# A change to a kernel

A Trainium2 kernel in Tile. Each change is traced through the code before it is run; then its result is given, and at the end why.

## The kernel

This version passes the check below. Parts that the changes do not touch are left out, as marked.

~~~python
from contextlib import ExitStack
import concourse.bass as bass
import concourse.tile as tile
from concourse import mybir
from concourse._compat import with_exitstack
from concourse.masks import make_causal_mask, make_identity
F32 = mybir.dt.float32
AF = mybir.ActivationFunctionType
ALU = mybir.AluOpType
AX = mybir.AxisListType
PSUM = bass.MemoryType.PSUM
P = 128
B, S, D = 4, 512, 512
H, DH = 16, 128
NE, F, NSH = 8, 352, 2
NC = D // P
NTB = S // P
GH = 4
NG = H // GH
HW = S // 2
QT = S // H
FCH = [(0, 128), (128, 128), (256, 96)]
FS = NSH * F
SCH = [(i * P, min(P, FS - i * P)) for i in range(-(-FS // P))]
EW = 2 * NC * F + len(FCH) * D
SW = 2 * NC * FS + len(SCH) * D
EGU = 2 * NC * F
TOPK = 2
CAP = B * S
NT = TOPK * B * S // P + NE - 1
NFILL = 15
NROW = NE * CAP + (NE - 1) * P
I32 = mybir.dt.int32
MASKED = -3.0e38
EPS = 1e-5
SA, CA, GA, SB, CB, GB = range(6)
# ... lines 37 to 55 left out
):
    nc = tc.nc
    qscale = DH**-0.5
    ENG = mybir.EngineType
    const = ctx.enter_context(tc.tile_pool(name="const", bufs=1))
    psum = ctx.enter_context(tc.tile_pool(name="psum", bufs=2, space=PSUM))
    small = ctx.enter_context(tc.tile_pool(name="small", bufs=4))
    work = ctx.enter_context(tc.tile_pool(name="work", bufs=2))
    banks = ExitStack()
    attention = True
    psum2 = banks.enter_context(tc.tile_pool(name="psum2", bufs=1, space=PSUM))
    def bank(tag, name):
        if tag in ("ps", "pt"):
            return psum.tile([P, 512], F32, tag=tag, name=name)
        bufs = {"w": 3, "po": 1}.get(tag) if attention else 2
        return psum2.tile([P, 512], F32, tag=tag, bufs=bufs, name=name)
    ident = const.tile([P, P], F32, name="ident")
    make_identity(nc, ident)
    cmask = const.tile([P, P], F32, name="cmask")
    make_causal_mask(nc, cmask, mask_val=MASKED)
    ones = const.tile([P, P], F32, name="ones")
    nc.gpsimd.memset(ones, 1.0)
    before = const.tile([P, P], F32, name="before")
    nc.gpsimd.affine_select(
        out=before,
        in_=ones,
        compare_op=ALU.is_gt,
        fill=0.0,
        base=0,
        pattern=[[1, P]],
        channel_multiplier=-1,
    )
    rank = const.tile([P, NE], F32, name="rank")
    slot0 = const.tile([P, NE], F32, name="slot0")
    full = const.tile([P, B * NTB], F32, name="full")
    ltri = const.tile([P, NE, NE], F32, name="ltri")
    tileno = const.tile([P, NT], F32, name="tileno")
# ... lines 93 to 101 left out
    nothing = const.tile([P, P], F32, name="nothing")
    nc.gpsimd.memset(nothing, 0.0)
    dram = ctx.enter_context(tc.tile_pool(name="dram", bufs=1, space=bass.MemoryType.DRAM))
    xs = dram.tile([NROW, D], F32, name="xs")
    ys = dram.tile([NT * P, D], F32, name="ys")
    cT = const.tile([P, NC, B], F32, name="cT")
    nc.sync.dma_start(out=cT, in_=cond)
    bqT = const.tile([P, H], F32, name="bqT")
    bkT = const.tile([P, H], F32, name="bkT")
    bvT = const.tile([P, H], F32, name="bvT")
    gwT = const.tile([P, NC, NE], F32, name="gwT")
    mod = const.tile([P, 2, NC, B], F32, name="mod")
    hots = [const.tile([P, B * NTB, NE], F32, name=f"hots_{k}") for k in range(TOPK)]
    cw = [const.tile([P, B * NTB], F32, name=f"cw_{k}") for k in range(TOPK)]
    slots = [const.tile([P, B * NTB], I32, name=f"slots_{k}") for k in range(TOPK)]
    at = const.tile([P, B * NTB, NE], F32, name="at")
    seen = const.tile([P, B * NTB + 1, NE], F32, name="seen")
    nc.gpsimd.memset(seen[:, 0, :], 0.0)
    xr = dram.tile([B - 1, P, NTB * D], F32, name="xr")
    h2 = dram.tile([B, P, NC * S], F32, name="h2")
    xres = {}
    mod_rows = dram.tile([6, B, D], F32, name="mod_rows")
    cs = small.tile([P, NC, B], F32, tag="cs", bufs=1, name="cs")
    nc.scalar.activation(cs, cT, AF.Silu)
    def load_wmod(pool, tag, sec):
        wm = pool.tile([P, NC, D], F32, tag=tag, bufs=2 if tag == "kT" else 1, name=f"wm_{sec}")
        nc.sync.dma_start(
            out=wm,
            in_=wmod[:, sec * D : (sec + 1) * D].rearrange("(c p) n -> p c n", p=P),
        )
        return wm
    def modulate(sec, wm):
        pm = bank("ps", f"pm_{sec}")[:B, :]
        for c in range(NC):
            nc.tensor.matmul(
                pm, lhsT=cs[:, c, :], rhs=wm[:, c, :], start=(c == 0), stop=(c == NC - 1)
            )
        row = work.tile([B, D], F32, tag="gy", name=f"row_{sec}")
        if sec in (CA, CB):
            nc.vector.tensor_scalar_add(row, pm, 1.0)
        elif sec in (SA, SB):
            nc.vector.tensor_copy(row, pm)
        else:
            sgn = work.tile([B, D], F32, tag="gy", name=f"sgn_{sec}")
            nc.vector.tensor_scalar(sgn, pm, 0.0, 2.0, op0=ALU.is_ge, op1=ALU.mult)
            nc.vector.tensor_scalar_mul(row, pm, -1.0)
            nc.vector.tensor_max(row, row, pm)
            nc.vector.tensor_scalar_max(row, row, 0.25)
            nc.vector.tensor_scalar_add(sgn, sgn, -1.0)
            nc.vector.tensor_mul(row, row, sgn)
        if sec in (SA, CA):
            pt = bank("pt", f"pmt_{sec}")
            for c in range(NC):
                nc.tensor.transpose(
                    pt[:, c * B : (c + 1) * B], row[:, c * P : (c + 1) * P], ident[:B, :B]
                )
            nc.vector.tensor_copy(
                mod[:, sec].rearrange("p c b -> p (c b)"), pt[:, : NC * B]
            )
        else:
            nc.sync.dma_start(out=mod_rows[sec], in_=row)
    def spread(dst, sec, b=None):
        if b is None:
            src = mod_rows[sec].unsqueeze(0).to_broadcast([P, B, D])
        else:
            src = mod_rows[sec, b : b + 1, :].to_broadcast([P, D])
        nc.sync.dma_start(out=dst, in_=src)
    right = ExitStack()
    left = ExitStack()
    h2s = {}
    def normed(b, n):
        if n == 1:
            src = xh = late["first"]
        else:
            src = xres[b]
            xh = work.tile([P, NTB, D], F32, tag="xh", bufs=1, name=f"xh_{n}_{b}")
            rows = [
                work.tile([P, D], F32, tag=f"rows{k}", bufs=1, name=f"rows{k}_{b}")
                for k in range(2)
            ]
            spread(rows[0], CB, b)
            spread(rows[1], SB, b)
        mv = small.tile([P, NTB, 2], F32, tag="mv", name=f"mv_{n}_{b}")
        for t in range(NTB):
            st = small.tile([P, 6], F32, tag="st", name=f"st_{n}_{b}_{t}")
            nc.vector.bn_stats(st, src[:, t, :])
            nc.vector.bn_aggr(mv[:, t, :], st)
            if t == 1:
                yield
        rstd = small.tile([P, NTB], F32, tag="rstd", name=f"rstd_{n}_{b}")
        nc.vector.tensor_scalar_add(rstd, mv[:, :, 1], EPS)
        nc.vector.reciprocal(rstd, rstd)
        nc.scalar.activation(rstd, rstd, AF.Sqrt)
        yield
        for t in range(NTB):
            nc.vector.tensor_scalar(
                xh[:, t, :],
                src[:, t, :],
                mv[:, t, 0:1],
                rstd[:, t : t + 1],
                op0=ALU.subtract,
                op1=ALU.mult,
            )
            if n == 2:
                nc.vector.tensor_mul(xh[:, t, :], xh[:, t, :], rows[0])
                nc.gpsimd.tensor_add(xh[:, t, :], xh[:, t, :], rows[1])
            if t == 1:
                yield
        late[b] = xh
    def turned_block(b, n, xh, c):
        pt = bank("pt", f"pln_{n}_{b}_{c}")
        for t in range(NTB):
            nc.tensor.transpose(
                pt[:, t * P : (t + 1) * P], xh[:, t, c * P : (c + 1) * P], ident
            )
        return pt
    def turn(b, c, xh, dst):
        pt = turned_block(b, 1, xh, c)
        kh, c2 = divmod(c, 2)
        dst = dst[:, 2 * kh : 2 * kh + 2, c2, :]
        pt = pt.rearrange("p (s w) -> p s w", s=2)
        scale, shift = mod[:, CA, c, b : b + 1], mod[:, SA, c, b : b + 1]
        if c2 == 0:
            nc.scalar.activation(dst, pt, AF.Identity, bias=shift, scale=scale)
        else:
            nc.vector.tensor_scalar(
                dst, pt, scale, shift, op0=ALU.mult, op1=ALU.add
            )
    def bc(a):
        return a.unsqueeze(2).to_broadcast([P, NTB, NE])
    def route(b, xh):
        def t8(tag):
            return small.tile([P, NTB, NE], F32, tag=tag, bufs=2, name=f"{tag}_{b}")
        def t1(tag):
            return small.tile([P, NTB], F32, tag=tag, bufs=2, name=f"{tag}_{b}")
        sc, red = t8("sc"), t1("red")
        hTs = {}
        def logits(c):
            pl = bank("w" if attention else "po", f"prt_{b}_{c}")[:, : NTB * NE]
            for t in range(NTB):
                nc.tensor.matmul(
# ... lines 243 to 249 left out
            if c == 0:
                nc.vector.tensor_copy(sc, pl)
            else:
                nc.vector.tensor_add(sc, sc, pl)
        for c in range(NC):
            pt = turned_block(b, 2, xh, c)
            if b + 1 < B:
                hTs[c] = work.tile([P, S], F32, tag="gy", name=f"hT_{b}_{c}")
            else:
                hTs[c] = h2s[b][:, c, :]
            nc.scalar.copy(hTs[c], pt)
            if b + 1 < B:
                nc.sync.dma_start(out=h2[b, :, c * S : (c + 1) * S], in_=hTs[c])
            if c > 0:
                logits(c - 1)
            yield
        logits(NC - 1)
        nc.vector.tensor_reduce(red, sc, AX.X, ALU.max)
        nc.vector.tensor_tensor(sc, sc, bc(red), ALU.subtract)
        nc.scalar.activation(sc, sc, AF.Exp)
        nc.vector.tensor_reduce(red, sc, AX.X, ALU.add)
        nc.vector.reciprocal(red, red)
        nc.vector.tensor_tensor(sc, sc, bc(red), ALU.mult)
        blks = slice(b * NTB, (b + 1) * NTB)
        def top(k):
            best, first = t1(f"m{k}"), t1(f"f{k}")
            hot = hots[k][:, blks, :]
            nc.vector.tensor_reduce(best, sc, AX.X, ALU.max)
            nc.vector.tensor_tensor(hot, sc, bc(best), ALU.is_equal)
            nc.vector.tensor_tensor(
                hot, hot, rank.unsqueeze(1).to_broadcast([P, NTB, NE]), ALU.mult
            )
            nc.vector.tensor_reduce(first, hot, AX.X, ALU.max)
            nc.vector.tensor_tensor(hot, hot, bc(first), ALU.is_equal)
            return best, hot
        m1, hot1 = top(0)
        nc.vector.scalar_tensor_tensor(
            sc, hot1, -2.0, sc, op0=ALU.mult, op1=ALU.add
        )
        m2, hot2 = top(1)
        den = t1("den")
        nc.vector.tensor_add(den, m1, m2)
        nc.vector.tensor_scalar_add(den, den, 1e-20)
# ... lines 293 to 295 left out
        yield
        hit = t8("hit")
        nc.vector.tensor_add(hit, hot1, hot2)
        for t in range(NTB):
            k = b * NTB + t
            nc.vector.tensor_add(seen[:, k + 1, :], seen[:, k, :], hit[:, t, :])
        pr = bank("pt", f"prk_{b}")[:, : NTB * NE]
        nc.tensor.matmul(
            pr, lhsT=before, rhs=hit.rearrange("p t e -> p (t e)"), start=True, stop=False
        )
        nc.tensor.matmul(
            pr,
            lhsT=ones,
# ... lines 309 to 312 left out
        nc.vector.tensor_tensor(
            at[:, blks, :],
            pr.rearrange("p (t e) -> p t e", e=NE),
            slot0.unsqueeze(1).to_broadcast([P, NTB, NE]),
            ALU.add,
        )
        for k, hot in ((0, hot1), (1, hot2)):
            mine, slot = t8("mine"), t1("slot")
            nc.vector.tensor_mul(mine, hot, at[:, blks, :])
            nc.vector.tensor_reduce(slot, mine, AX.X, ALU.add)
            nc.vector.tensor_copy(slots[k][:, blks], slot)
            for t in range(NTB):
                sent = nc.gpsimd.indirect_dma_start(
# ... lines 326 to 328 left out
                    ),
                    in_=xh[:, t, :],
                    in_offset=None,
                )
# ... lines 333 to 335 left out
    def plan_tiles(shp):
        def t(tag, *dims, dt=F32):
            return shp.tile([P, *dims], dt, tag=tag, name=tag)
        def over(a, n):
            return a.unsqueeze(1).to_broadcast([P, n, a.shape[1]])
        def each(a, n):
            return a.unsqueeze(2).to_broadcast([P, a.shape[1], n])
        pn = bank("pt", "pn")[:, :NE]
        nc.tensor.matmul(pn, lhsT=ones, rhs=seen[:, B * NTB, :], start=True, stop=True)
        count = t("count", NE)
        nc.vector.tensor_copy(count, pn)
        begun = t("begun", NE, B * NTB)
        nc.vector.tensor_tensor(
            begun, each(count, B * NTB), over(full, NE), ALU.is_gt
        )
        tiles = t("tiles", NE)
        nc.vector.tensor_reduce(tiles, begun, AX.X, ALU.add)
        upto = t("upto", NE, NE)
        nc.vector.tensor_tensor(upto, ltri, over(tiles, NE), ALU.mult)
        ends = t("ends", NE)
        nc.vector.tensor_reduce(ends, upto, AX.X, ALU.add)
        past = t("past", NT, NE)
        nc.vector.tensor_tensor(past, each(tileno, NE), over(ends, NT), ALU.is_ge)
        which = t("which", NT)
        nc.vector.tensor_reduce(which, past, AX.X, ALU.add)
        nc.vector.tensor_scalar_min(which, which, float(NE - 1))
        expert_of = t("expert_of", NT, dt=I32)
        nc.vector.tensor_copy(expert_of, which)
        step = t("step", NE)
        nc.vector.tensor_scalar(
            step, tiles, float(-P), float(CAP), op0=ALU.mult, op1=ALU.add
        )
        nc.vector.tensor_tensor(past, past, over(step, NT), ALU.mult)
        nc.vector.tensor_reduce(which, past, AX.X, ALU.add)
        nc.vector.scalar_tensor_tensor(
            which, tileno, float(P), which, op0=ALU.mult, op1=ALU.add
        )
        row_of = t("row_of", NT, dt=I32)
        nc.vector.tensor_copy(row_of, which)
        move = t("move", NE)
        nc.vector.tensor_sub(move, ends, tiles)
        nc.vector.scalar_tensor_tensor(
            move, move, float(P), slot0, op0=ALU.mult, op1=ALU.subtract
        )
        nc.vector.tensor_add(at, at, over(move, B * NTB))
        rows = []
        for k in range(TOPK):
            mine, row, found = t("mine", B * NTB, NE), t("row", B * NTB), t(f"rows{k}", B * NTB, dt=I32)
            nc.vector.tensor_mul(mine, hots[k], at)
            nc.vector.tensor_reduce(row, mine, AX.X, ALU.add)
            nc.vector.tensor_copy(found, row)
            rows.append(found)
        return expert_of, row_of, rows
    PROD = [(0, 0), (1, 2), (6, 3), (3, 6), (4, 1), (5, 5), (2, 4)]
    def sums_of_a(eng, w):
        eng.tensor_add(w[:, 4], w[:, 2], w[:, 3])
        eng.tensor_sub(w[:, 2], w[:, 0], w[:, 2])
        eng.tensor_sub(w[:, 5], w[:, 4], w[:, 0])
        eng.tensor_sub(w[:, 6], w[:, 1], w[:, 5])
    def sums_of_b(eng, w):
        eng.tensor_sub(w[:, 4], w[:, 3], w[:, 1])
        eng.tensor_sub(w[:, 1], w[:, 1], w[:, 0])
        eng.tensor_sub(w[:, 5], w[:, 3], w[:, 1])
        eng.tensor_sub(w[:, 6], w[:, 5], w[:, 2])
    att = left.enter_context(tc.tile_pool(name="att", bufs=2))
    wts = right.enter_context(tc.tile_pool(name="wts", bufs=2, side="right"))
    def seven(name, n, mm, take):
        def product(k):
            w = bank("w", f"w{k}_{name}")[:, :n]
            mm(k - 1, w)
            return w
        def tmp(k):
            return att.tile(
                [P, n], F32, tag=f"{k}_{n}", bufs=1, name=f"{k}_{name}"
            )
        p1, u2, u3 = (tmp(k) for k in ("p1", "u2", "u3"))
        p5 = tmp("p5") if "p5" in take else None
        take["p1"](p1, product(1))
        yield
        take["11"](product(2), p1)
        yield
        take["u2"](u2, product(6), p1)
        yield
        take["u3"](u3, product(7), u2)
        yield
        w5 = product(5)
        if "p5" in take:
            take["p5"](p5, w5)
        take["22"](p5 if "p5" in take else w5, u3)
        u4 = None
        if "u4" in take:
            u4 = tmp("u4")
            take["u4"](u4, p5 if "p5" in take else w5, u2)
        yield
        take["21"](product(4), u3)
        yield
        take["12"](product(3), *((p5, u2) if u4 is None else (u4,)))
    sbk = const.tile([P, H], F32, name="sbk")
    dbk = const.tile([P, H // 2], F32, name="dbk")
    dbq = const.tile([P, H // 2], F32, name="dbq")
    def load_wq(j):
        w = wts.tile([P, 7, 2, DH], F32, tag="wq", name="wq")
        nc.sync.dma_start(out=w[:, :4].rearrange("p q c n -> p (q c n)"), in_=wq[j])
        sums_of_a(nc.gpsimd, w)
        return w
    def load_wk(i):
        w = wts.tile([P, 7, 2, DH], F32, tag="wk", name="wk")
        nc.sync.dma_start(out=w[:, :4].rearrange("p q c n -> p (q c n)"), in_=wk[i])
        sums_of_a(nc.gpsimd, w)
        return w
    def load_wv(g):
        w = wts.tile([P, 7, 2, 2 * DH], F32, tag="wv", bufs=1, name="wv")
        nc.sync.dma_start(out=w[:, :4].rearrange("p q c n -> p (q c n)"), in_=wv[g])
        sums_of_a(nc.gpsimd, w)
        return w
    def load_wo(b, g):
        w = att.tile([P, 2, 7, HW], F32, tag="wo", bufs=1, name=f"wo_{b}_{g}")
        nc.sync.dma_start(
            out=w[:, :, :4, :].rearrange("p h q n -> p h (q n)"),
            in_=wo[g].rearrange("p (h q) -> p h q", h=2),
        )
        nc.gpsimd.tensor_mul(
            w[:, :, :4, :].rearrange("p h (k s) n -> p h k (s n)", k=2),
            w[:, :, :4, :].rearrange("p h (k s) n -> p h k (s n)", k=2),
            ga_bc[b].unsqueeze(1).unsqueeze(1).to_broadcast([P, 2, 2, D]),
        )
        sums_of_b(nc.gpsimd, w.rearrange("p h q n -> p q h n"))
        return w
    def project_q(b, j, w, qT):
        def mm(i, dst):
            sa, sb_ = PROD[i]
            for c in range(2):
                nc.tensor.matmul(
                    dst,
                    lhsT=w[:, sa, c, :],
                    rhs=h7[b][:, sb_, c, :],
                    start=c == 0,
                    stop=c == 1,
                )
        tokens = qT.rearrange("p (t j) -> p t j", j=H)
        def out(r, s):
            return tokens[:, s * HW : (s + 1) * HW, j + r * (H // 2)]
        bias, d = bqT[:, j : j + 1], dbq[:, j : j + 1]
        yield from seven(
            f"q_{b}_{j}",
            HW,
            mm,
            {
                "p1": lambda o, p: nc.scalar.activation(o, p, AF.Identity, bias=bias),
                "u2": lambda o, p, u: nc.vector.tensor_add(o, p, u),
                "u3": lambda o, p, u: nc.vector.scalar_tensor_tensor(
                    o, p, d, u, op0=ALU.add, op1=ALU.add
                ),
                "22": lambda p, u3: nc.vector.tensor_add(out(1, 1), p, u3),
                "u4": lambda o, p, u2: nc.vector.tensor_add(o, p, u2),
                "21": lambda p, u3: nc.vector.tensor_sub(out(1, 0), u3, p),
                "11": lambda p, p1: nc.vector.tensor_add(out(0, 0), p, p1),
                "12": lambda p, u4: nc.vector.tensor_add(out(0, 1), p, u4),
            },
        )
    def project_k(b, g, ws2, kT):
        def mm(k, dst):
            sa, sb_ = PROD[k]
            for q in range(2):
                for c in range(2):
                    nc.tensor.matmul(
                        dst[:, q * HW : (q + 1) * HW],
                        lhsT=ws2[q][:, sa, c, :],
                        rhs=h7[b][:, sb_, c, :],
                        start=q == 0 and c == 0,
                        stop=q == 1 and c == 1,
                    )
        def out(r, s):
            return kT[:, :, r, s * HW : (s + 1) * HW]
        def by_pair(a):
            return a.rearrange("p (q n) -> p q n", q=2)
        def biased(o, p, biases, scale):
            for q in range(2):
                nc.scalar.activation(
                    o[:, q], p[:, q], AF.Identity, bias=biases[q], scale=scale
                )
        def add(o, p, u, scale=qscale):
            nc.vector.scalar_tensor_tensor(
                o, by_pair(p), scale, by_pair(u), op0=ALU.mult, op1=ALU.add
            )
# ... lines 521 to 523 left out
        def u3(o, p, u):
            biased(by_pair(o), by_pair(p), d, qscale)
            nc.gpsimd.tensor_add(o, o, u)
# ... lines 527 to 539 left out
                "u4": lambda o, p5, u2: nc.gpsimd.tensor_add(o, p5, u2),
# ... lines 541 to 544 left out
    def halves(a):
        return a.rearrange("p (t n) -> p t n", t=2)
    def project_v(b, g, w, v):
        def mm(k, dst):
            sa, sb_ = PROD[k]
            for t2 in range(2):
                for c in range(2):
                    nc.tensor.matmul(
                        dst[:, t2 * HW : (t2 + 1) * HW],
                        lhsT=h7[b][:, sb_, c, t2 * P : (t2 + 1) * P],
                        rhs=w[:, sa, c, :],
                        start=t2 == 0 and c == 0,
                        stop=t2 == 1 and c == 1,
                    )
        def out(r, s):
            return v[:, 2 * s : 2 * s + 2, r * HW : (r + 1) * HW]
# ... lines 561 to 573 left out
                "u4": lambda o, p5, u2: nc.gpsimd.tensor_add(o, p5, u2),
# ... lines 575 to 578 left out
    def project_out(b, g, oSs, w):
        def mm(k, dst):
            sa, sb_ = PROD[k]
            for t2 in range(2):
                for hp in range(2):
                    nc.tensor.matmul(
                        dst[:, t2 * HW : (t2 + 1) * HW],
                        lhsT=oSs[hp][:, sa, t2 * P : (t2 + 1) * P],
                        rhs=w[:, hp, sb_, :],
                        start=t2 == 0 and hp == 0,
                        stop=t2 == 1 and hp == 1,
                    )
        def into(r, s):
            return xres[b][:, 2 * r : 2 * r + 2, s * HW : (s + 1) * HW]
        def add(eng, r, s, *terms):
            for t in terms:
                eng.tensor_add(into(r, s), into(r, s), halves(t))
        def last(p, p5, u2):
            add(nc.vector, 0, 1, p)
            add(nc.gpsimd, 0, 1, p5, u2)
        def less(p, u3):
            nc.vector.tensor_sub(into(1, 0), into(1, 0), halves(p))
            add(nc.gpsimd, 1, 0, u3)
        def first(p, p1):
            add(nc.vector, 0, 0, p)
            add(nc.gpsimd, 0, 0, p1)
        yield from seven(
# ... lines 606 to 608 left out
            {
                "p1": lambda o, p: nc.scalar.copy(o, p),
                "u2": lambda o, p, u: nc.vector.tensor_add(o, p, u),
                "u3": lambda o, p, u: nc.vector.tensor_add(o, p, u),
# ... lines 613 to 619 left out
    QO = [i * (i + 1) // 2 * P for i in range(NTB)]
    KO = [0, 512, 896, 1152]
    def scores(name, u, h, qT, kT, prob):
        rsum = small.tile([P, NTB], F32, tag="rsum", name=f"rsum_{name}")
        for i in range(NTB):
# ... lines 625 to 635 left out
            nmax = small.tile([P, 1], F32, tag="nmax", name=f"nmax_{name}_{i}")
# ... lines 637 to 641 left out
            if i + 1 == NTB:
                nc.vector.reciprocal(rsum, rsum)
                for k in range(NTB):
                    blk = prob[:, QO[k] : QO[k] + (k + 1) * P]
                    nc.scalar.mul(blk, blk, rsum[:, k : k + 1])
            else:
                yield
    def attend(name, u, h, prob, v, oS):
        probT = att.tile([P, 10 * P], F32, tag="probT", bufs=1, name=f"probT_{name}")
        for js in ((0,), (1,), (2, 3)):
            pt = bank("pt", f"ppt_{name}_{js[0]}")
            at = 0
            for j in js:
                for i in range(j, NTB):
                    nc.tensor.transpose(
                        pt[:, at : at + P],
                        prob[:, QO[i] + j * P : QO[i] + (j + 1) * P],
                        ident,
                    )
                    at += P
            dst = probT[:, KO[js[0]] : KO[js[0]] + at]
            if js[0] != 1:
                nc.vector.tensor_copy(dst, pt[:, :at])
            else:
                nc.scalar.copy(dst, pt[:, :at])
            yield
        po = bank("po", f"po_{name}")
        for j in range(NTB):
            nc.tensor.matmul(
                po[:, j * P :],
                lhsT=v()[:, j, u * DH : (u + 1) * DH],
                rhs=probT[:, KO[j] : KO[j] + (NTB - j) * P],
                start=(j == 0),
                stop=(j == NTB - 1),
            )
        nc.scalar.activation(
            oS[:, u % 2 : 4 : 2, :],
            po.rearrange("p (s n) -> p s n", s=2),
            AF.Identity,
            bias=bvT[:, h : h + 1],
        )
        if u % 2 == 1:
            sums_of_a(nc.gpsimd, oS)
    h7, ga_bc, late = {}, {}, {}
    def load_first(b):
        late["first"] = work.tile([P, NTB, D], F32, tag="xh", bufs=1, name=f"xh_1_{b}")
        nc.sync.dma_start(
            out=late["first"], in_=x[b].rearrange("(t p) d -> p t d", p=P)
        )
    def load_x(b):
        xres[b] = work.tile([P, NTB, D], F32, tag="xres", bufs=1, name=f"xres_{b}")
        nc.sync.dma_start(out=xres[b], in_=x[b].rearrange("(t p) d -> p t d", p=P))
    load_first(0)
    wm = load_wmod(att, "v", SA)
    wm2 = load_wmod(att, "kT", CA)
    for dst, src in ((bqT, bq), (bkT, bk), (bvT, bv), (gwT, router)):
        nc.sync.dma_start(out=dst, in_=src)
    wk_t = [load_wk(0), load_wk(1)]
    wq_t = [load_wq(0), load_wq(1)]
    wv_t = [load_wv(0)]
    nc.vector.tensor_scalar_mul(sbk, bkT, qscale)
    nc.vector.tensor_sub(dbk, sbk[:, 1:H:2], sbk[:, 0:H:2])
    nc.vector.tensor_sub(dbq, bqT[:, H // 2 :], bqT[:, : H // 2])
    bo_bc = const.tile([P, D], F32, name="bo_bc")
    def quadrants(b):
        h7[b] = att.tile([P, 7, 2, HW], F32, tag="h7", bufs=1, name=f"h7_{b}")
        for c in range(NC):
            turn(b, c, late["first"], h7[b])
            if c == NC - 1:
                sums_of_b(nc.vector, h7[b])
            else:
                yield
    def with_bias(b):
        ga_bc[b] = att.tile([P, D], F32, tag="ga_bc", bufs=1, name=f"ga_bc_{b}")
        spread(ga_bc[b], GA, b)
        gbo = work.tile([P, D], F32, tag="gy", name=f"gbo_{b}")
        nc.gpsimd.tensor_mul(gbo, bo_bc, ga_bc[b])
        for t in range(NTB):
            nc.gpsimd.tensor_add(xres[b][:, t, :], xres[b][:, t, :], gbo)
    NGB = B * NG
    kTs, vs, oSs, wos, qTs = {}, {}, {}, {}, {}
    def next_k(G):
        b, g = divmod(G, NG)
        kTs[G] = att.tile([P, 2, 2, S], F32, tag="kT", name=f"kT_{b}_{g}")
        yield from project_k(b, g, [wk_t.pop(0), wk_t.pop(0)], kTs[G])
        if G + 1 < NGB:
            wk_t.extend(load_wk(2 * ((g + 1) % NG) + q) for q in range(2))
    def next_q(b, j):
        if j == 0:
            qTs[b] = att.tile([P, H * S], F32, tag="qT", bufs=1, name=f"qT_{b}")
        yield from project_q(b, j, wq_t.pop(0), qTs[b])
        if j + 2 < H // 2 or b + 1 < B:
            wq_t.append(load_wq((j + 2) % (H // 2)))
    def queries(b):
        return in_order(*(next_q(b, j) for j in range(H // 2)))
    def next_v(G):
        b, g = divmod(G, NG)
        vs[G] = att.tile([P, NTB, GH * DH], F32, tag="v", bufs=1, name=f"v_{G}")
        yield from project_v(b, g, wv_t.pop(0), vs[G])
        if G + 1 < NGB:
            wv_t.append(load_wv((g + 1) % NG))
    def next_o(G):
        yield from project_out(*divmod(G, NG), oSs.pop(G), wos.pop(G))
        if (G + 1) % NG:
            wos[G + 1] = load_wo(*divmod(G + 1, NG))
    def first_half(G, u, prob):
        b, g = divmod(G, NG)
        yield from scores(f"{G}_{u}", u, g * GH + u, qTs[b], kTs[G], prob)
    def second_half(G, u, prob):
        if u % 2 == 0:
            oSs.setdefault(G, []).append(
                att.tile([P, 7, HW], F32, tag="oS", name=f"oS_{G}_{u}")
            )
        h = G % NG * GH + u
        yield from attend(f"{G}_{u}", u, h, prob, lambda: vs[G], oSs[G][-1])
    def second_norm(b):
        yield from normed(b, 2)
        nc.sync.dma_start(out=xr[b], in_=xres[b].rearrange("p t d -> p (t d)"))
        yield
        yield from route(b, late[b])
    def by_turns(*gens):
        gens = list(gens)
        while gens:
            for gen in list(gens):
                if next(gen, gens) is gens:
                    gens.remove(gen)
                yield
    def in_order(*gens):
        for gen in gens:
            while next(gen, gens) is not gens:
                yield
            yield
    def steps(gen, n):
        for k in range(n):
            next(gen)
            if k + 1 < n:
                yield
    def weave(main, n, fill, count):
        done = 0
        for k in range(n):
            next(main, None)
            while done * n < count * (k + 1):
                done += 1
                next(fill, None)
    def drain(gen):
        for _ in gen:
            pass
    SEVEN = 7
    with tc.manual_schedule(engines={ENG.PE, ENG.SP}):
        modulate(SA, wm)
        modulate(CA, wm2)
        drain(normed(0, 1))
        drain(quadrants(0))
        drain(next_k(0))
        weave(queries(0), 8 * SEVEN, next_v(0), SEVEN)
        mods = [GA, SB, CB, GB]
        wm = load_wmod(work, "xh", mods[0])
        pending = None
        fill = iter(())
        for G in range(NGB):
            b, g = divmod(G, NG)
            for u in range(GH):
                prob = att.tile([P, 10 * P], F32, tag="prob", name=f"prob_{G}_{u}")
                parts = [first_half(G, u, prob)]
                if pending is not None:
                    parts.append(second_half(*pending))
                pending = (G, u, prob)
                count = 0
                if u == 0:
                    fill = next_k(G + 1) if g == 0 else iter(())
                    count = 2
                elif u == 1 and g > 0:
                    fill = in_order(next_v(G), next_o(G - 1))
                    count = 2 * SEVEN
                elif u == 2 and g == 3 and b + 1 < B:
                    fill = in_order(quadrants(b + 1), next_k(G + 1))
                    count = NC
                elif u == 2 and 0 < g < 3:
                    fill = next_k(G + 1)
                    count = 3
                    if g == 2 and b + 1 < B:
                        fill = by_turns(fill, normed(b + 1, 1))
                        count = 5
                else:
                    count = 4 if g < 3 else SEVEN
                if g == 0 and b > 0:
                    if u == 0:
                        late["second"] = second_norm(b - 1)
                        fill = by_turns(fill, steps(late["second"], 9))
                    count = (4, 4, 5, 3)[u]
                main = by_turns(*parts)
                next(parts[0])
                weave(main, 4 * len(parts), fill, count)
                if u == 3 or (u == 1 and g > 0):
                    drain(fill)
                    fill = iter(())
                if b > 0 and (g, u) == (1, 0):
                    drain(late["second"])
                if g == 3 and u == 3 and b + 1 < B:
                    long = in_order(second_half(*pending), next_o(G), next_v(G + 1))
                    weave(queries(b + 1), 8 * SEVEN, long, 4 + 2 * SEVEN)
                    pending = None
                if mods:
                    modulate(mods[0], wm)
                    if mods.pop(0) == GA:
                        load_x(0)
                        nc.sync.dma_start(out=bo_bc, in_=bo.to_broadcast([P, D]))
                        with_bias(0)
                        wos[0] = load_wo(0, 0)
                    if mods:
                        wm = load_wmod(work, "xh", mods[0])
                if b + 1 < B:
                    if (g, u) == (1, 2):
                        load_first(b + 1)
                if b > 0 and (g, u) == (0, 3):
                    load_x(b)
                    with_bias(b)
                    wos[G] = load_wo(b, 0)
                k, n = GH * G + u - 1, NROW // P // NFILL
                if 0 <= k < NFILL:
                    nc.sync.dma_start(
                        out=xs[k * n * P : (k + 1) * n * P, :].rearrange(
                            "(p n) (c w) -> p (n c) w", p=P, w=P
                        ),
                        in_=nothing.unsqueeze(1).to_broadcast([P, n * NC, P]),
                    )
            if G == NGB - 1:
                right.close()
        shp = right.enter_context(tc.tile_pool(name="shared", bufs=1, side="right"))
        ws = shp.tile([P, 2 * NC * FS], F32, name="ws")
        nc.sync.dma_start(out=ws, in_=wshr[:, : 2 * NC * FS])
        drain(second_half(*pending))
        drain(next_o(NGB - 1))
    left.close()
    banks.close()
    moe = left.enter_context(tc.tile_pool(name="moe", bufs=2, reuse_waits="tile"))
    attention = False
    psum2 = banks.enter_context(tc.tile_pool(name="psum3", bufs=2, space=PSUM))
    gb_bc = moe.tile([P, B, D], F32, tag="gb_bc", bufs=1, name="gb_bc")
    sgu = ws.rearrange("p (w c f) -> p w c f", w=2, c=NC)
    sdn = moe.tile([P, len(SCH), D], F32, tag="sdn", bufs=1, name="sdn")
    def shared_hidden(b, k):
# ... lines 884 to 895 left out
        sg = moe.tile([P, S], F32, tag="sg", name=f"sg_{b}_{k}")
        nc.scalar.activation(sg[:fn, :], pg[:fn, :], AF.Silu)
        hid = moe.tile([P, S], F32, tag="hid", bufs=len(SCH) + 1, name=f"hid_{b}_{k}")
        nc.vector.tensor_mul(hid[:fn, :], sg[:fn, :], pu[:fn, :])
        return hid
    def shared_down(b, hids):
        for t in range(NTB):
# ... lines 903 to 912 left out
            sy = work.tile([P, D], F32, tag="gy", name=f"sy_{bt}")
# ... lines 914 to 917 left out
    wgu = [moe.tile([P, EGU], F32, tag=f"wgu{j}", bufs=1, name=f"wgu{j}") for j in range(2)]
    wdn = [moe.tile([P, EW - EGU], F32, tag=f"wdn{j}", bufs=1, name=f"wdn{j}") for j in range(2)]
    expert = {}
    def other(i):
        if i < 2:
            return {}
        return dict(
            cond=expert[i] != expert[i - 2]
        )
    def load_in(i):
        expert[i] = e = nc.sync.value_load(
            expert_of[0:1, i : i + 1], min_val=0, max_val=NE - 1
        )
        nc.sync.dma_start(
            out=wgu[i % 2],
            in_=wexp[bass.ds(e, 1), :, :EGU].rearrange("o p w -> p (o w)"),
            **other(i),
        )
    def load_rows(i):
        r = nc.sync.value_load(row_of[0:1, i : i + 1], min_val=0, max_val=NROW - P)
        xt = moe.tile([P, D], F32, tag="xt", bufs=3, name=f"xt_{i}")
        nc.sync.dma_start(out=xt, in_=xs[bass.ds(r, P), :])
        return xt
    def load_down(i):
        e = expert[i]
        nc.sync.dma_start(
            out=wdn[i % 2],
            in_=wexp[bass.ds(e, 1), :, EGU:].rearrange("o p w -> p (o w)"),
            **other(i),
        )
    def tile_in(i, xt):
        pt = bank("pt", f"pxt_{i}")
        for c in range(NC):
            nc.tensor.transpose(
                pt[:, c * P : (c + 1) * P], xt[:, c * P : (c + 1) * P], ident
            )
        xT = moe.tile([P, NC, P], F32, tag="xT", name=f"xT_{i}")
        nc.vector.tensor_copy(xT.rearrange("p c s -> p (c s)"), pt)
        return xT
    def tile_hidden(i, xT):
# ... lines 958 to 969 left out
        sg = moe.tile([P, F], F32, tag="tsg", name=f"tsg_{i}")
        nc.scalar.activation(sg, pg[:, :F], AF.Silu)
        ht = moe.tile([P, F], F32, tag="ht", name=f"ht_{i}")
        nc.vector.tensor_mul(ht, sg, pu[:, :F])
        return ht
    def tile_turn(i, ht):
        pt = bank("pt", f"pht_{i}")
        for k, (f0, fn) in enumerate(FCH):
            nc.tensor.transpose(pt[:fn, k * P : (k + 1) * P], ht[:, f0 : f0 + fn], ident)
        hT_t = moe.tile([P, len(FCH), P], F32, tag="hTt", name=f"hTt_{i}")
        nc.vector.tensor_copy(
            hT_t[:, 0:2, :].rearrange("p k s -> p (k s)"), pt[:, : 2 * P]
        )
        nc.scalar.copy(hT_t[:96, 2, :], pt[:96, 2 * P : 3 * P])
        return hT_t
    def tile_down(i, hT_t):
        py = bank("po", f"pyt_{i}")
        for k, (_, fn) in enumerate(FCH):
# ... lines 988 to 994 left out
        yt = moe.tile([P, D], F32, tag="yt", name=f"yt_{i}")
        nc.scalar.copy(yt, py)
        return yt
    def keep(i, yt):
        nc.sync.dma_start(out=ys[i * P : (i + 1) * P, :], in_=yt)
    half = B // 2
    def finish(bt):
        b, t = divmod(bt, NTB)
        nc.sync.dma_start(out=out[b, t * P : (t + 1) * P, :], in_=xres[b][:, t, :])
    y_sb = []
    def fetch(n, bt):
        if not y_sb:
            y_sb.append(work.tile([P, 2, TOPK, D], F32, tag="xh", bufs=1, name="y_sb"))
        y = y_sb[0][:, n % 2]
        for k in range(TOPK):
            nc.gpsimd.indirect_dma_start(
                out=y[:, k, :],
                out_offset=None,
                in_=ys,
                in_offset=bass.IndirectOffsetOnAxis(ap=rows[k][:, bt : bt + 1], axis=0),
            )
    def combine(n, bt):
        b, t = divmod(bt, NTB)
        y1, y2 = (y_sb[0][:, n % 2, k, :] for k in range(TOPK))
        nc.vector.tensor_scalar_mul(y1, y1, cw[0][:, bt : bt + 1])
        nc.vector.scalar_tensor_tensor(
            y2, y2, cw[1][:, bt : bt + 1], y1, op0=ALU.mult, op1=ALU.add
        )
        nc.vector.tensor_mul(y2, y2, gb_bc[:, b, :])
        nc.gpsimd.tensor_add(xres[b][:, t, :], xres[b][:, t, :], y2)
        if b < half:
            finish(bt)
    with tc.manual_schedule(engines={ENG.PE, ENG.DVE, ENG.Activation, ENG.SP}):
        def load_h2(b):
            h2s[b] = moe.tile([P, NC, S], F32, tag="h2", bufs=2, name=f"h2s_{b}")
            nc.sync.dma_start(out=h2s[b].rearrange("p c s -> p (c s)"), in_=h2[b])
        load_h2(0)
        nc.sync.dma_start(
            out=sdn.rearrange("p k d -> p (k d)"), in_=wshr[:, 2 * NC * FS :]
        )
        spread(gb_bc, GB)
        load_h2(1)
        for b in range(B - 1):
            xres[b] = moe.tile([P, NTB, D], F32, tag=f"xr{b}", bufs=1, name=f"xr_{b}")
            nc.sync.dma_start(out=xres[b].rearrange("p t d -> p (t d)"), in_=xr[b])
        steps = [(b, k) for b in range(B) for k in range(len(SCH))]
        first, rest = steps[: len(steps) // 2], steps[len(steps) // 2 :]
        hids = {b: [] for b in range(B)}
        def shared(b, k):
            hids[b].append(shared_hidden(b, k))
            if k == 0 and b % half > 0:
                shared_down(b - 1, hids.pop(b - 1))
        for n, step in enumerate(first):
            shared(*step)
            if n == 0:
                for _ in normed(B - 1, 2):
                    pass
                xh = late[B - 1]
            elif n == 2:
                h2s[B - 1] = moe.tile([P, NC, S], F32, tag="h2b", bufs=1, name="h2s_last")
                routing = route(B - 1, xh)
                next(routing)
            elif 2 < n < 7:
                next(routing)
            elif n == 7:
                next(routing)
                expert_of, row_of, rows = plan_tiles(shp)
                load_h2(2)
            elif n == 8:
                load_in(0)
                load_in(1)
                load_down(0)
                load_down(1)
            elif n == 10:
                xts = {0: load_rows(0), 1: load_rows(1)}
        shared_down(half - 1, hids.pop(half - 1))
        turned = {0: tile_in(0, xts.pop(0))}
        flat, made = {}, {}
        for i in range(NT + 1):
            if i < NT:
                ht = tile_hidden(i, turned.pop(i))
                if i + 2 < NT:
                    load_in(i + 2)
                    xts[i + 2] = load_rows(i + 2)
                if i + 1 < NT:
                    turned[i + 1] = tile_in(i + 1, xts.pop(i + 1))
            if i >= 1:
                yt = tile_down(i - 1, flat.pop(i - 1))
                if i + 1 < NT:
                    load_down(i + 1)
# ... lines 1085 to 1088 left out
        for n, step in enumerate(rest):
            if n == 0:
                fetch(0, order[0])
                fetch(1, order[1])
            elif n <= len(order) // 2:
                for m in (2 * n - 2, 2 * n - 1):
                    combine(m, order[m])
                    if m + 2 < len(order):
                        fetch(m + 2, order[m + 2])
            shared(*step)
        shared_down(B - 1, hids.pop(B - 1))
    banks.close()
    left.close()
    right.close()
def kernel(**inputs):
# ... lines 1104 to 1107 left out
    def per_head(v):
        return v.reshape(H, DH).T
    def by_chunk(w):
        e, k, n = w.shape
        c = -(-k // P)
        full = np.zeros((e, c * P, n), w.dtype)
        full[:, :k] = w
        return full.reshape(e, c, P, n).transpose(0, 2, 1, 3).reshape(e, P, c * n)
    def chunked(w):
        return w.T.reshape(NC, P, w.shape[0]).transpose(1, 0, 2)
    def by_quadrant(w, r):
        n = w.shape[-1]
        w = w.reshape(2, 2, P, 2, r, n)
        return w.transpose(4, 2, 3, 0, 1, 5).reshape(r, P, 8 * n)
# ... lines 1122 to 1124 left out
    given = {
# ... lines 1126 to 1132 left out
        ),
        "wo": wo_h.reshape(NG, 2, 2, DH, 2, HW)
        .transpose(0, 3, 1, 2, 4, 5)
        .reshape(NG, P, 8 * HW),
        "bq": per_head(a["attn_bq"]),
        "bk": per_head(a["attn_bk"]),
        "bv": per_head(a["attn_bv"]),
        "bo": a["attn_bo"].reshape(1, D),
        "cond": chunked(a["c"]),
        "wmod": a["wmod"],
# ... lines 1143 to 1162 left out
    for name, v in given.items():
        v = np.ascontiguousarray(v)
        arrays[f"in_{name}_dram"] = v
        args.append(
            nc.dram_tensor(
# ... lines 1168 to 1170 left out
    args.append(nc.dram_tensor("out_0_dram", (B, S, D), F32, kind="ExternalOutput").ap())
# ... lines 1172 to 1176 left out
~~~

## The check

Each version is built for the chip and then run in the instruction-level simulator with its race detector on. The run must end, and the outputs must be finite and agree with the reference within bounds. A version can fail by a data race, a semaphore race, a deadlock, NaN or inf, wrong values, a read of memory that it has not written, or a refusal by the build. The simulator fills memory that was never written with NaN and refuses most reads of bytes that still belong to an earlier tile. Tile gives a tile its slot at its first write; tiles of one tag take their slots in the order in which the code first writes them, while other ready work may be reordered; a deadlock over slots is found when the kernel is built.

## Change 1, to the kernel above

~~~diff
--- before.py
+++ after.py
@@ -175,12 +175,7 @@
         else:
             src = xres[b]
             xh = work.tile([P, NTB, D], F32, tag="xh", bufs=1, name=f"xh_{n}_{b}")
-            rows = [
-                work.tile([P, D], F32, tag=f"rows{k}", bufs=1, name=f"rows{k}_{b}")
-                for k in range(2)
-            ]
-            spread(rows[0], CB, b)
-            spread(rows[1], SB, b)
+            rows = late["mod"]
         mv = small.tile([P, NTB, 2], F32, tag="mv", name=f"mv_{n}_{b}")
         for t in range(NTB):
             st = small.tile([P, 6], F32, tag="st", name=f"st_{n}_{b}_{t}")
@@ -208,6 +203,13 @@
             if t == 1:
                 yield
         late[b] = xh
+    def load_rows_of(b):
+        late["mod"] = [
+            work.tile([P, D], F32, tag=f"rows{k}", bufs=1, name=f"rows{k}_{b}")
+            for k in range(2)
+        ]
+        spread(late["mod"][0], CB, b)
+        spread(late["mod"][1], SB, b)
     def turned_block(b, n, xh, c):
         pt = bank("pt", f"pln_{n}_{b}_{c}")
         for t in range(NTB):
@@ -270,6 +272,7 @@
         nc.vector.tensor_reduce(red, sc, AX.X, ALU.add)
         nc.vector.reciprocal(red, red)
         nc.vector.tensor_tensor(sc, sc, bc(red), ALU.mult)
+        yield
         blks = slice(b * NTB, (b + 1) * NTB)
         def top(k):
             best, first = t1(f"m{k}"), t1(f"f{k}")
@@ -283,6 +286,7 @@
             nc.vector.tensor_tensor(hot, hot, bc(first), ALU.is_equal)
             return best, hot
         m1, hot1 = top(0)
+        yield
         nc.vector.scalar_tensor_tensor(
             sc, hot1, -2.0, sc, op0=ALU.mult, op1=ALU.add
         )
@@ -299,6 +303,7 @@
         for t in range(NTB):
             k = b * NTB + t
             nc.vector.tensor_add(seen[:, k + 1, :], seen[:, k, :], hit[:, t, :])
+        yield
         pr = bank("pt", f"prk_{b}")[:, : NTB * NE]
         nc.tensor.matmul(
             pr, lhsT=before, rhs=hit.rearrange("p t e -> p (t e)"), start=True, stop=False
@@ -316,6 +321,7 @@
             slot0.unsqueeze(1).to_broadcast([P, NTB, NE]),
             ALU.add,
         )
+        yield
         for k, hot in ((0, hot1), (1, hot2)):
             mine, slot = t8("mine"), t1("slot")
             nc.vector.tensor_mul(mine, hot, at[:, blks, :])
@@ -711,9 +717,10 @@
                 sums_of_b(nc.vector, h7[b])
             else:
                 yield
-    def with_bias(b):
+    def load_ga(b):
         ga_bc[b] = att.tile([P, D], F32, tag="ga_bc", bufs=1, name=f"ga_bc_{b}")
         spread(ga_bc[b], GA, b)
+    def with_bias(b):
         gbo = work.tile([P, D], F32, tag="gy", name=f"gbo_{b}")
         nc.gpsimd.tensor_mul(gbo, bo_bc, ga_bc[b])
         for t in range(NTB):
@@ -787,15 +794,30 @@
         for _ in gen:
             pass
     SEVEN = 7
+    def rest_of_modulation():
+        mods = [GA, SB, CB, GB]
+        wm = load_wmod(work, "xh", mods[0])
+        while mods:
+            yield
+            modulate(mods[0], wm)
+            if mods.pop(0) == GA:
+                load_x(0)
+                nc.sync.dma_start(out=bo_bc, in_=bo.to_broadcast([P, D]))
+                load_ga(0)
+                with_bias(0)
+                wos[0] = load_wo(0, 0)
+            if mods:
+                wm = load_wmod(work, "xh", mods[0])
+            yield
     with tc.manual_schedule(engines={ENG.PE, ENG.SP}):
         modulate(SA, wm)
         modulate(CA, wm2)
         drain(normed(0, 1))
         drain(quadrants(0))
         drain(next_k(0))
-        weave(queries(0), 8 * SEVEN, next_v(0), SEVEN)
-        mods = [GA, SB, CB, GB]
-        wm = load_wmod(work, "xh", mods[0])
+        fill = by_turns(next_v(0), rest_of_modulation())
+        weave(queries(0), 8 * SEVEN, fill, 2 * SEVEN + 1)
+        drain(fill)
         pending = None
         fill = iter(())
         for G in range(NGB):
@@ -806,57 +828,59 @@
                 if pending is not None:
                     parts.append(second_half(*pending))
                 pending = (G, u, prob)
-                count = 0
-                if u == 0:
-                    fill = next_k(G + 1) if g == 0 else iter(())
-                    count = 2
-                elif u == 1 and g > 0:
-                    fill = in_order(next_v(G), next_o(G - 1))
-                    count = 2 * SEVEN
-                elif u == 2 and g == 3 and b + 1 < B:
-                    fill = in_order(quadrants(b + 1), next_k(G + 1))
-                    count = NC
-                elif u == 2 and 0 < g < 3:
-                    fill = next_k(G + 1)
-                    count = 3
-                    if g == 2 and b + 1 < B:
-                        fill = by_turns(fill, normed(b + 1, 1))
-                        count = 5
+                if u == 0 and g == 0 and b > 0:
+                    fill, count = next_o(G - 1), SEVEN
+                elif u == 0 and g == 0:
+                    fill, count = next_k(G + 1), 2
+                elif u == 1 and g == 0 and b > 0:
+                    late["second"] = second_norm(b - 1)
+                    fill = by_turns(next_k(G + 1), steps(late["second"], SEVEN))
+                    count = 5
+                elif g == 0:
+                    count = (0, 2, 2, 2)[u] if b == 0 else 5
+                elif u == 0:
+                    if g == 1 and b > 0:
+                        fill, count = late["second"], SEVEN
+                    elif g < 3:
+                        keys = next_k(G + 1)
+                        fill, count = steps(keys, 3), 3
+                elif u == 1:
+                    fill, count = in_order(next_v(G), next_o(G - 1)), 2 * SEVEN
+                elif g < 3:
+                    if u == 2:
+                        if g == 1 and b > 0:
+                            keys = next_k(G + 1)
+                        fill = keys
+                        if g == 2 and b + 1 < B:
+                            fill = by_turns(fill, normed(b + 1, 1))
+                    count = 4
+                elif b + 1 == B:
+                    count = 0
+                elif u == 2:
+                    fill, count = in_order(quadrants(b + 1), next_k(G + 1)), NC
                 else:
-                    count = 4 if g < 3 else SEVEN
-                if g == 0 and b > 0:
-                    if u == 0:
-                        late["second"] = second_norm(b - 1)
-                        fill = by_turns(fill, steps(late["second"], 9))
-                    count = (4, 4, 5, 3)[u]
+                    count = SEVEN
                 main = by_turns(*parts)
                 next(parts[0])
                 weave(main, 4 * len(parts), fill, count)
-                if u == 3 or (u == 1 and g > 0):
+                if u == 3 or (g == 0 and u == 0 and b > 0) or (g > 0 and u < 2):
                     drain(fill)
                     fill = iter(())
-                if b > 0 and (g, u) == (1, 0):
-                    drain(late["second"])
                 if g == 3 and u == 3 and b + 1 < B:
-                    long = in_order(second_half(*pending), next_o(G), next_v(G + 1))
-                    weave(queries(b + 1), 8 * SEVEN, long, 4 + 2 * SEVEN)
+                    long = in_order(second_half(*pending), next_v(G + 1))
+                    weave(queries(b + 1), 8 * SEVEN, long, 4 + SEVEN)
                     pending = None
-                if mods:
-                    modulate(mods[0], wm)
-                    if mods.pop(0) == GA:
-                        load_x(0)
-                        nc.sync.dma_start(out=bo_bc, in_=bo.to_broadcast([P, D]))
-                        with_bias(0)
-                        wos[0] = load_wo(0, 0)
-                    if mods:
-                        wm = load_wmod(work, "xh", mods[0])
                 if b + 1 < B:
-                    if (g, u) == (1, 2):
+                    if (g, u) == (2, 0):
                         load_first(b + 1)
+                if b > 0 and (g, u) == (0, 1):
+                    load_ga(b)
+                    wos[G] = load_wo(b, 0)
                 if b > 0 and (g, u) == (0, 3):
                     load_x(b)
                     with_bias(b)
-                    wos[G] = load_wo(b, 0)
+                if (g, u) == (3, 0):
+                    load_rows_of(b)
                 k, n = GH * G + u - 1, NROW // P // NFILL
                 if 0 <= k < NFILL:
                     nc.sync.dma_start(
~~~

### Trace

1. The hunks, in order.
 - `normed`: the `rows0`/`rows1` tiles (`work`, bufs=1) come from `late["mod"]`, and the new `load_rows_of(b)` fills them.
 - `route`: four new `yield` lines, after the softmax, after `top(0)`, after the `seen` sums and after `at`.
 - `with_bias` is split, with `load_ga` taking the `ga_bc` tile (`att`, bufs=1).
 - `rest_of_modulation` moves the four remaining modulation sections (`xh`, `gy`, `ps`, `wo`, `xres`) in beside `queries(0)` and `next_v(0)`.
 - The main loop gets a new fill plan. `next_k(G + 1)` is cut into `steps(keys, 3)` at u=0 and the rest at u=2, `next_o` of a batch's last group moves to the next batch, and the drains and loads move (tags `kT`, `oS`, `wo`, `p1_n`, `u2_n`, `u3_n`, PSUM `w`).

2. Does `normed(b, 2)` find `late["mod"]`? `load_rows_of(b)` is called at (g, u) = (3, 0) of batch b. `second_norm(b - 1)` starts at (0, 1) of the next batch, and batch 3's norm runs after the loop. `mod_rows[CB]` and `mod_rows[SB]` are written before the main loop. Each read has an earlier writer under that name.

3. Does `rest_of_modulation` finish? It has 8 yields, so 9 turns. `next_v(0)` has six yields in `seven`, so 7 turns. The weave asks for 2*7+1 = 15 of 16 turns, and `drain(fill)` takes the remainder. Each `wm` in `xh` is read by its `modulate` before the next one is loaded. `queries(0)` uses n = HW = 256, so its temporaries are `u2_256` and do not meet the `_512` tags of `next_v(0)`. `GA` is stored to `mod_rows` before `load_ga(0)` spreads it. This place closes.

4. Batch 0, g=0: `next_k(1)` is the fill at u=0. The counts are 2, 2, 2, 2, and it is drained at u=3. No other `seven` of width 512 runs between, so its temporaries have one owner.

5. Batch 0, g=1, u=0 (G=1): `keys = next_k(G + 1)` and `fill, count = steps(keys, 3), 3`. `steps` calls `next(gen)` three times. In `seven` these are `take["p1"]`, `take["11"]` and `take["u2"](u2, product(6), p1)`. The drain at g>0, u<2 ends only the `steps` wrapper; `keys` stays suspended after u2. Is the kT slot free? kTs[2] takes the slot of kTs[0], whose last `scores` was completed in G=0. Yes, that closes.

6. Batch 0, g=1, u=1: the fill is `in_order(next_v(1), next_o(0))`, drained at the end of u=1. Does `next_v(1)` share temporaries with the suspended `next_k(2)`? The tile is `att.tile([P, n], F32, tag=f"{k}_{n}", bufs=1, ...)`. `project_k` writes `dst[:, q * HW : (q + 1) * HW]` for q=0,1 and `project_v` writes the same two halves for t2=0,1. Both products therefore span 2*256 = 512 columns, the full width of a bank. The lines passing n in these two are left out, but the written columns and bank width give 512 for both. The tag is `u2_512` for both, with one slot.

7. Is the first `u2` still live then? Its later readers are `take["u3"](u3, product(7), u2)`, whose printed body is `nc.gpsimd.tensor_add(o, o, u)`, and `take["u4"]`, printed as `nc.gpsimd.tensor_add(o, p5, u2)`. Both belong to steps 4 and 5 of `keys`, which the code reaches only at u=2 (`fill = keys`). The slot cannot be released before those two have run.

8. Could those readers run early? K's u3 reads `product(7)`, a TensorE product. PE is in `tc.manual_schedule(engines={ENG.PE, ENG.SP})`, so its instructions keep code order, and K's product(7) stands after all of `next_v(1)` and `next_o(0)`. The question is then whether PE can get past those while `next_v(1)`'s u2 is unwritten.

9. Run `next_v(1)` by hand with the three `w` slots. Products 1 and 2 are evacuated through p1; K's p1 had its last read at u2, so the p1 slot is free. Product 6 goes to a `w` bank, but its evacuation writes u2 and waits for the slot. Product 7 takes a second bank; its u3 needs u2, so that bank stays held. Product 5 takes the third; it may be freed by a p5 copy (the `u4` line names p5). Product 4 would then hold that bank too, since `take["21"]` needs u3. Product 3 finds no free `w` bank. PE stops there, before K's product(7).

10. The cycle: v's u2 write waits for K's u2 release; that waits for K's u3; that waits for K's product(7) on PE; that stands behind v's product 3; that waits for a bank held by v's product 6, whose reader is v's u2 write. Reordering DVE, ACT or Pool cannot break it, because every link is a slot, a read of what an earlier instruction writes, or PE's code order. The old code started this `next_k` at u=2, after the u=1 drain, so `keys` was never suspended across another 512-wide `seven`. G=2 has the same pattern with `next_k(3)`.

11. The other places, briefly. The tail calls `next(routing)` at n=2, at n=3..6 and at n=7, six times in all, and that part is unchanged. `route` now yields four times in the chunk loop, then after the softmax, then after `top(0)`. The sixth `next` stops there, so batch 3 never runs `top(1)`, and `seen[:, 16, :]`, which `plan_tiles` reads through `rhs=seen[:, B * NTB, :]`, is never written. This would be a read of unwritten memory, but only in a run. For b>0, `steps(late["second"], 7)` does not exhaust its generator, and `late["second"]` is drained at (1, 0). `next_o` at (0, 0) is drained there, before `load_ga(b)` takes `ga_bc`; that closes.

12. Weighing. Two faults are certain on the printed lines. The slot cycle over `u2_512` at G=1, u=1 is met while the kernel is built, before any instruction runs. The unfinished routing of batch 3 would show only in simulation. The build is forecast to report a deadlock over slots. The left-out lambdas could change this only by not writing u2, which the printed readers of u2 exclude.

Verdict before the run: it deadlocks (chance of passing: 3 in 100).

### Result

The version deadlocked.

~~~text
DeadlockException: Deadlock detected!
Tile wv_1264 (needed by I-1265, InstDMACopy from kernel.py::454) is waiting for a slot of tag 'wv' (without tag= or offset=, a tile's tag is its name) of pool 'wts' (bufs=1); all of that tag's slots are held by wv_748.
Tile u2_v_0_1_1197 (needed by I-1225, InstTensorTensor from kernel.py::573) is waiting for a slot of tag 'u2_512' of pool 'att' (bufs=1); all of that tag's slots are held by u2_k_0_2_1114.
Tile w3_v_0_1_1258 (needed by I-1259, InstMatmult from kernel.py::558) is waiting for a slot of tag 'w' of pool 'psum2' (bufs=3); all of that tag's slots are held by w4_v_0_1_1247, w6_v_0_1_1220, w7_v_0_1_1226.
If the tiles on a line above must be live at the same time, raise bufs= for their tag or give some of them another tag.
  line 1196, in kernel: with tile.TileContext(nc) as tc:
~~~

## Trying a fix

Steps 5 to 10 found it: `u2_v_0_1_1197` (I-1225) waits for `u2_512`, held by `u2_k_0_2_1114`; `w3_v_0_1_1258` (I-1259) then finds w4, w6 and w7 in all three `w` slots. `wv_1264` queues behind. Step 11's unfinished tail routing needs mending too.

~~~diff
--- before.py
+++ after.py
@@ -411,7 +411,11 @@
             mm(k - 1, w)
             return w
-        def tmp(k):
+        def tmp(k, tag=None):
             return att.tile(
-                [P, n], F32, tag=f"{k}_{n}", bufs=1, name=f"{k}_{name}"
+                [P, n],
+                F32,
+                tag=f"{tag or k}_{n}",
+                bufs=2 if k == "u2" else 1,
+                name=f"{k}_{name}",
             )
         p1, u2, u3 = (tmp(k) for k in ("p1", "u2", "u3"))
@@ -431,5 +435,5 @@
         u4 = None
         if "u4" in take:
-            u4 = tmp("u4")
+            u4 = tmp("u4", "p1")
             take["u4"](u4, p5 if "p5" in take else w5, u2)
         yield
@@ -1082,5 +1086,5 @@
                 next(routing)
             elif n == 7:
-                next(routing)
+                drain(routing)
                 expert_of, row_of, rows = plan_tiles(shp)
                 load_h2(2)
~~~

A second `u2` slot serves `next_v` and then `next_o` while `keys` keeps its own. Space stays level: `u4` moves into the slot of `p1`, whose last read comes two steps earlier, saving 3 KiB per partition against 3 KiB added. `drain(routing)` finishes batch 3's routing before `plan_tiles`, whatever yields the left-out lines hold. The remaining risk is a further fault, in the reordered loads or the simulated run, that the deadlock hid. Chance of passing: 83 in 100.

The patched version passed the check.

The run confirms both mends together for the check; it was not run on a chip. The patch cures the slot circle and keeps the split of `next_k`. It adds order: after a run that has a `u4`, the next run of the same width must wait with its `p1` for that `u4`'s last read, and `drain(routing)` bunches the rest of batch 3's routing at n=7. By the code, running `next_k` whole at u=0 would end the circle too. Neither mend was run alone, and no run shows whether the second `u2` slot would have fitted without moving `u4`.

## Why change 1 failed

The rule that decides the case is the code's own: `bufs=1` with tag `f"{k}_{n}"`, where tiles of one tag take their slots in the order in which the code first writes them; PE's fixed order under `tc.manual_schedule` is the link that step 10 traced. A run of `seven` paused between a temporary's write and its last read keeps that slot from every other run of the same width.

Before the change each 512-wide run was finished before the next one started, which protected the single slots.

The second rule concerns the tail: a fixed number of `next(routing)` calls has to carry `route` past every write it makes, `seen` among them, or the generator has to be drained before `plan_tiles`.

On a chip. The build stops while the instructions are being ordered, so no program exists and nothing reaches a chip.

The trace in hindsight. Steps 5 to 10 decided the case, and they hold. The message settles two doubts: the width 512, which step 6 inferred because the lines passing n are left out, and step 9's "may be freed by a p5 copy", since the held banks are those of products 4, 6 and 7.

The second fault of step 11 was never run by itself, as the build stopped first.

To carry over. When a generator is paused midway and resumed later, list the tiles it still holds at the pause. Check whether the work in between needs a slot of a tag that has none left, while the last reads of the held tiles can come only after that work on an engine kept in code order. When yields are added, recount the fixed `next` calls.
